# A change to a kernel

A Trainium2 kernel in raw Bass. Each change is traced through the code before it is run; then its result is given, and at the end why.

## The inputs

The reference program's inputs, by name, type and shape:

~~~text
L0_attn_x: float32 [8, 1024, 256]
L0_attn_Wq: float32 [16, 256, 16]
L0_attn_Wk: float32 [16, 256, 16]
L0_attn_Wv: float32 [16, 256, 16]
L0_ffn_Wg: float32 [256, 1024]
L0_ffn_bg: float32 [1024]
L0_ffn_Wu: float32 [256, 1024]
L0_ffn_bu: float32 [1024]
L0_ffn_Wd: float32 [1024, 256]
L0_ffn_bd: float32 [256]
L0_ffn_Wq: float32 [256, 512]
L0_ffn_keys: float32 [4, 64, 2, 64]
L0_ffn_down_embed: float32 [1024, 256]
L0_ffn_up_embed: float32 [1024, 256]
L1_attn_wq: float32 [128, 256]
L1_attn_wk: float32 [128, 256]
L1_attn_wv: float32 [128, 256]
L1_attn_wo: float32 [256, 128]
L1_ffn_Wm: float32 [256, 256]
L1_ffn_bm: float32 [256]
L1_ffn_expert_emb: float32 [32, 16]
L1_ffn_W1: float32 [16, 32, 128]
L1_ffn_b1: float32 [16, 128]
L1_ffn_W2: float32 [16, 128, 32]
L1_ffn_b2: float32 [16, 32]
L1_ffn_Wo: float32 [256, 256]
L1_ffn_bo: float32 [256]
~~~

## The kernel

This version passes the check below. Parts that the changes do not touch are left out, as marked.

~~~python
from contextlib import ExitStack
import numpy as np
import concourse.bass as bass
from concourse import mybir
F32 = mybir.dt.float32
BF16 = mybir.dt.bfloat16
F32R = mybir.dt.float32r
ALU = mybir.AluOpType
ACT = mybir.ActivationFunctionType
AX = mybir.AxisListType
P = 128
D = 256
DC = D // P
T = 1024
KT = T // P
BANK = 512
EPS = 1e-5
FAR = -1e30
def wait(engine, sem, value):
    if not isinstance(value, int) or value > 0:
        engine.wait_ge(sem, value)
# ... lines 22 to 26 left out
            def _(sp):
                for b in range(B):
                    sp.dma_start(X[:, KT * b:KT * (b + 1), :],
                                 x[b].rearrange("(t p) d -> p t d", p=P)).then_inc(loaded[b], 16)
                loads(sp)
            @block.gpsimd
            def _(pool):
                consts(pool)
            @block.vector
            def _(dve):
                for b in range(B):
                    dve.wait_ge(loaded[b], 16)
                    for t in range(KT):
                        tile_stats(nc, X, STATS, KT * b + t)
def tile_stats(nc, X, STATS, t):
    nc.vector.bn_stats(STATS[:, t, :], X[:, t, :])
def ln_scales(nc, STATS, MEAN, RS, tag, loads=None, consts=None):
# ... lines 44 to 50 left out
                def _(sp):
                    loads(sp)
            if consts is not None:
                @block.gpsimd
                def _(pool):
                    consts(pool)
# ... lines 57 to 80 left out
            def _(act):
                act.wait_ge(var_ready, 1)
                nc.scalar.activation(SD, VE, ACT.Sqrt).then_inc(sd_ready, 1)
def causal_attention(nc, x, X, STATS, MEAN, RS, B, Wq, Wk, Wv, ident, identb):
# ... lines 85 to 91 left out
    KR = len(PARTS_Q) * HS
    KW = 62
    KM = KW + 2
    SCALE = 1.0 / float(np.sqrt(D))
# ... lines 96 to 98 left out
    GROUPS = [(g, c, kt) for g in range(2) for c in range(2) for kt in range(4 * (c + 1))]
# ... lines 100 to 118 left out
        at = 6
# ... lines 120 to 141 left out
        total, spent, at, done = sum(w for _, w in pieces), 0.0, 0, 0.0
# ... lines 143 to 155 left out
        n, (g, c, _) = i // NG, GROUPS[i % NG]
# ... lines 157 to 168 left out
    with ExitStack() as ctx:
        def sb(name, shape, dt=F32):
            return ctx.enter_context(nc.sbuf_tensor(name, shape, dt))
        def sem(name):
            return ctx.enter_context(nc.semaphore(name))
# ... lines 174 to 178 left out
        XT = sb("xnT", [P, DC, T])
        V = sb("values", [P, 2, KT, HH * HV + 32 - HV])
        QS = sb("q_stack", [P, 2, NPAIR, T], F32R)
        KS = sb("k_stack", [P, 2, NPAIR, T], F32R)
        PT = sb("probsT", [P, NPT, G, BANK])
        PC = sb("split_parts", [P, 3, 2, BANK], F32R)
        XN = sb("xn", [P, 2, D])
        M2 = sb("maxima", [P, HH, 2 * KT])
        NM = sb("row_max", [P, 2, G * KT])
        MP = sb("max_parts", [G * KT, 2, P], F32R)
        OS = sb("outT", [P, 2, BANK])
        RZ = sb("recip_sum", [P, 4, G])
        WS = [PT[:, 0, i, :].rearrange("p (c f h d) -> p c f d h", c=DC, f=2, h=HH) for i in range(2)]
        ON = OS[:, :, 0:4 * G * HS].rearrange("p a (t j d) -> p a t j d", t=4, j=G)
        F = [ctx.enter_context(nc.psum_tensor(f"front{i}", [P, BANK], F32)) for i in range(3)]
        ST = [ctx.enter_context(nc.psum_tensor(f"scoresT{i}", [P, 2, BANK], F32)) for i in range(2)]
# ... lines 195 to 197 left out
        weights_in = sem("weights_in")
# ... lines 199 to 203 left out
        xn_ready = sem("xn_ready")
        front_done = sem("front_done")
        freed = {False: sem("front_free"), True: sem("front_free_act")}
# ... lines 207 to 216 left out
        pv_done = sem("pv_done")
# ... lines 218 to 247 left out
        block = ctx.enter_context(nc.Block())
# ... lines 249 to 296 left out
        def _(pool):
            for i in MASKED:
                pool.wait_ge(probs_ready, 2 * i + 2)
                at = first_query(*GROUPS[i % NG][1:])
                tile = PT[:, i % NPT, :, at:at + P]
                nc.gpsimd.affine_select(out=tile, in_=tile, compare_op=ALU.is_ge, fill=0.0, base=0,
                                        pattern=[[0, G], [1, P]], channel_multiplier=-1).then_inc(masked, 1)
# ... lines 304 to 312 left out
            def turn_x(k, n, t):
                pe.wait_ge(xn_ready, KT * (n // 2) + t + 1)
                bank_free(k)
                for c in range(DC):
                    mm = nc.tensor.transpose(F[k % 3][:, c * P:(c + 1) * P], XN[:, t % 2, c * P:(c + 1) * P], ident[:, :])
                mm.then_inc(front_done, 1)
# ... lines 319 to 409 left out
            def turn_x(k, n, t):
                act.wait_ge(front_done, k + 1)
                nc.scalar.activation(XT[:, :, t * P:(t + 1) * P], F[k % 3][:, 0:D].rearrange("p (c t) -> p c t", c=DC),
                                     ACT.Copy).then_inc(freed[True], 1)
            def values(k, n, q):
                if q == 0 and n >= 2:
                    act.wait_ge(pv_done, NG * (n - 1))
                act.wait_ge(front_done, k + 1)
                nc.scalar.activation(V[:, n % 2, 4 * q:4 * q + 4, 0:HH * HV].rearrange("p t (h d) -> p t h d", h=HH)[:, :, :, 0:HS],
                                     F[k % 3][:, :].rearrange("p (t h d) -> p t h d", t=4, h=HH), ACT.Copy)\
                  .then_inc(freed[True], 1)
            def project(k, n, u):
                at, uses = (4 * n + u) % 3, (4 * n + u) // 3
                wait(act, parts_stored[at], 16 * 3 * uses)
                act.wait_ge(front_done, k + 1)
                nc.scalar.activation(PC[:, at, 0, :], F[k % 3][:, :], ACT.Copy).then_inc(rounded, 1)
# ... lines 426 to 450 left out
            def norm(b, t):
                at = KT * b + t
                nc.vector.tensor_scalar(XN[:, t % 2, :], X[:, at, :], MEAN[:, at:at + 1], RS[:, at:at + 1],
                                        ALU.subtract, ALU.mult).then_inc(xn_ready, 1)
            def turn_x(k, n, t):
                if t == 0:
                    norm(n // 2, 0)
                    norm(n // 2, 1)
                if t + 2 < KT:
                    dve.wait_ge(front_done, k + 1)
                    norm(n // 2, t + 2)
            def project(k, n, u):
                dve.wait_ge(rounded, SPLITS.index(("p", n, u)) + 1)
                at = (4 * n + u) % 3
                nc.vector.tensor_tensor(PC[:, at, 1, :], F[k % 3][:, :], PC[:, at, 0, :].bitcast(F32), ALU.subtract)\
                  .then_inc(freed[False], 1)
# ... lines 467 to 511 left out
def expert_weights(nc, WQ, KY, DN, loaded, MT, DT, WQT, KB, ident):
    NK, _, H, KD = KY.shape
    NB = DN.shape[1]
# ... lines 515 to 575 left out
def expert_ffn(nc, X, STATS, MEAN, RS, B, Wg, bg, Wu, bu, Wd, bd, Wq, keys, down, up, ident):
    H, NK, _, KD = keys.shape
    NE = down.shape[0]
    NB = NE // P
# ... lines 580 to 583 left out
    TM = TT * P
# ... lines 585 to 587 left out
    with ExitStack() as ctx:
        def sb(name, shape, dt=F32):
            return ctx.enter_context(nc.sbuf_tensor(name, shape, dt))
        def sem(name):
            return ctx.enter_context(nc.semaphore(name))
# ... lines 593 to 601 left out
        XN = sb("xn0", [P, 2, D])
        XT = sb("xnT0", [P, 2, DC, TM])
        SM = sb("sims", [P, 2, TT, 2, H, NK])
        A = sb("pair_sums", [P, H, NE])
        S = sb("expert_weight", [P, TT, NE])
# ... lines 607 to 612 left out
        NMX = sb("neg_max", [P, TT * H])
        RZ = sb("recip_z", [P, TT * H])
        SUM = sb("weight_sum", [P, TT])
# ... lines 616 to 621 left out
        DN = early[:, sizes[2]:sizes[3]].rearrange("p (b d) -> p b d", b=NB)
# ... lines 623 to 643 left out
        weights_in = sem("weights0_in")
        ln_scales(nc, STATS, MEAN, RS, "f0", loads)
        expert_weights(nc, WQ, KY, DN, prep_in, MT, DT, WQT, KB, ident)
        R = [ctx.enter_context(nc.psum_tensor(f"dense{i}", [P, BANK], F32)) for i in range(4)]
        E = [ctx.enter_context(nc.psum_tensor(f"pair_exp{i}", [P, NE], F32)) for i in range(2)]
        biased = sem("biased")
        xn_ready = sem("xn0_ready")
        front_done = sem("front0_done")
        front_free = sem("front0_free")
# ... lines 653 to 666 left out
        w_ready = sem("w_ready")
        out_done = sem("out_done")
        out_free = sem("out_free")
        block = ctx.enter_context(nc.Block())
        def front_at(m, kind, t):
            return 2 * TT * m + TT * kind + t + 1
        def ring(m):
            units = []
# ... lines 675 to 680 left out
        def _(pe):
# ... lines 682 to 693 left out
            def turn_weights(bank, m, t, a):
                pe.wait_ge(s_ready, m + 1)
                for e in range(4):
                    mm = nc.tensor.transpose(bank[:, e * P:(e + 1) * P],
                                             S[:, t, (4 * a + e) * P:(4 * a + e + 1) * P], ident[:, :])
                mm.then_inc(st_done, 1)
            def consumed(unit):
                kind, m, t, a = unit
# ... lines 702 to 705 left out
            def ring_unit(m, j):
                units = ring(m)
# ... lines 708 to 711 left out
                kind, n, t, a = units[j]
# ... lines 713 to 770 left out
            for k in range(4 * TT):
                m, kind, t = k // (2 * TT), k // TT % 2, k % TT
# ... lines 773 to 803 left out
        def _(act):
# ... lines 805 to 826 left out
            def exps(m, t):
# ... lines 828 to 830 left out
                T = TT * m + t
# ... lines 832 to 852 left out
            for m in range(NM):
                units = ring(m)
# ... lines 855 to 863 left out
        def _(dve):
            dve.wait_ge(weights_in, ALL_IN)
            def norm(m, t):
# ... lines 867 to 870 left out
                at = TT * m + t
                nc.vector.tensor_scalar(XN[:, t % 2, :], X[:, at, :], MEAN[:, at:at + 1], RS[:, at:at + 1],
                                        ALU.subtract, ALU.mult).then_inc(xn_ready, 1)
            def top_sims(m, t):
                wait(dve, masked, H * TT * m)
                dve.wait_ge(front_free, front_at(m, 1, t))
# ... lines 877 to 879 left out
            def candidates(m):
                dve.drain()
# ... lines 882 to 884 left out
                dve.drain()
# ... lines 886 to 888 left out
            def less_max(m):
                dve.drain()
                nc.vector.tensor_scalar(NMX[:, :], T8[:, :, 0], -1.0, None, ALU.mult)
                nc.vector.tensor_tensor(TD[:, :, :], T8[:, :, :], T8[:, :, 0:1].to_broadcast([P, TT * H, TOPK]), ALU.subtract)
                dve.drain()
                dve.sem_inc(td_ready, 1)
            def hidden(m, f):
                dve.wait_ge(u_done, FB * m + f + 1)
                dve.wait_ge(dg_free, ND * m + NB + f + 1)
                nc.vector.scalar_tensor_tensor(out=HT[:, f, :], in0=R[2 + f % 2][:, :], scalar=buc[:, f:f + 1],
                                               in1=GS[:, f % 2, :], op0=ALU.add, op1=ALU.mult).then_inc(h_done, 1)
            def top_sum(m):
                dve.wait_ge(e8_ready, m + 1)
                nc.vector.tensor_reduce(RZ[:, :], E8[:, :, :], AX.X, ALU.add)
                dve.drain()
                nc.vector.reciprocal(RZ[:, :], RZ[:, :]).then_inc(rz_ready, 1)
                dve.wait_ge(rz_ready, m + 1)
            def mask(m, t, h):
                T = TT * m + t
                dve.wait_ge(e_ready, H * T + h + 1)
                nc.vector.scalar_tensor_tensor(out=E[h % 2][:, :], in0=A[:, h, :],
                                               scalar=T8[:, H * t + h, TOPK - 1:TOPK], in1=E[h % 2][:, :],
                                               op0=ALU.is_ge, op1=ALU.mult).then_inc(masked, 1)
            def sum_up(m, t, h):
                T = TT * m + t
                dve.wait_ge(masked, H * T + h + 1)
                if h == 1:
                    dve.wait_ge(s_begun, T + 1)
                else:
                    dve.wait_ge(summed, 3 * T + h - 1)
                nc.vector.scalar_tensor_tensor(out=S[:, t, :], in0=E[h % 2][:, :], scalar=RZ[:, H * t + h:H * t + h + 1],
                                               in1=S[:, t, :], op0=ALU.mult, op1=ALU.add,
                                               accum_out=SUM[:, t:t + 1] if h == H - 1 else None).then_inc(summed, 1)
# ... lines 922 to 926 left out
            def rest_to_last(m):
                dve.drain()
                nc.vector.tensor_scalar(SUM[:, :], SUM[:, :], -1.0, float(H), ALU.mult, ALU.add)
                dve.drain()
                nc.vector.tensor_tensor(S[:, :, NE - 1], S[:, :, NE - 1], SUM[:, :], ALU.add).then_inc(s_ready, 1)
            def weigh(m, t, a):
                dve.wait_ge(st_done, 2 * (TT * m + t) + a + 1)
                dve.wait_ge(dg_free, ND * m + NB)
                part = SD[:, 4 * a:4 * a + 4, t * P:(t + 1) * P]
                j = [u[1:] for u in ring(m)].index((m, t, a))
                nc.vector.tensor_tensor(part, R[j % 2][:, :].rearrange("p (e t) -> p e t", e=4), part, ALU.mult)\
                  .then_inc(w_ready, 1)
            def add(m, t):
                if t == 0:
                    dve.wait_ge(biased, m + 1)
                dve.wait_ge(out_done, TT * m + t + 1)
                nc.vector.tensor_tensor(X[:, TT * m + t, :], X[:, TT * m + t, :], R[2 + t % 2][:, 0:D], ALU.add)\
                  .then_inc(out_free, 1)
            def first_half(m):
# ... lines 946 to 948 left out
                for f in range(FB):
# ... lines 950 to 956 left out
                    if m + 2 < NM and f >= FB - 2:
                        norm(m + 2, f - (FB - 2))
            def second_half(m):
# ... lines 960 to 962 left out
                for t in range(TT):
                    weigh(m, t, 0)
                    weigh(m, t, 1)
                    if t:
                        add(m, t - 1)
                    if t == 1 and m + 2 < NM:
                        norm(m + 2, 2)
                        norm(m + 2, 3)
# ... lines 971 to 974 left out
                add(m, TT - 1)
                dve.drain()
                for t in range(TT):
                    tile_stats(nc, X, STATS, TT * m + t)
            for m in range(2):
                for t in range(TT):
                    norm(m, t)
            for t in range(TT):
                top_sims(0, t)
            candidates(0)
            for t in range(TT):
                top_pairs(0, t)
            less_max(0)
            for f in range(FB):
                hidden(0, f)
            top_sum(0)
            for t in range(TT):
                choose(0, t)
            rest_to_last(0)
            for t in range(TT):
                top_sims(1, t)
            candidates(1)
            for t in range(TT):
                top_pairs(1, t)
            less_max(1)
            norm(2, 0)
            norm(2, 1)
            second_half(0)
            for m in range(1, NM):
                first_half(m)
                second_half(m)
def rotation_tables(T, hd):
# ... lines 1007 to 1261 stand in the diff
    G = P // HD
    HC = D // P
    H = G * HC
    TT = 4
    TM = TT * P
    NM = B * KT // TT
    NU = HC * E
    NP = 2 * NU
    HPB = 3
    GE, GGROUPS = 4, 4
    NG = NU // GE
    with ExitStack() as ctx:
        def sb(name, shape, dt=F32):
            return ctx.enter_context(nc.sbuf_tensor(name, shape, dt))
        def sem(name):
            return ctx.enter_context(nc.semaphore(name))
        wm = sb("wm_sb", [P, DC, D])
        wo = sb("wo_sb", [P, HC, D])
        w1s = sb("w1_stack", [P, E, I], F32R)
        w2 = sb("w2_sb", [I, E, HD])
        embd = sb("emb_diag", [P, G, E])
        bmc = sb("bm_col", [P, HC])
        b1c = sb("b1_col", [I, E])
        b2c = sb("b2_col", [P, E])
        bor = sb("bo_rows", [P, D])
        XN = sb("xn2", [P, TT, D])
        XT = sb("xnT2", [P, DC, TM])
        HX = sb("slices", [P, HC, TM])
        PCH = sb("slice_parts", [P, HC, 2, TM], F32R)
        HS = sb("slice_stack", [P, 2, H, TM], F32R)
# ... lines 1292 to 1298 left out
        RZ = sb("gate_recip", [P, TT, H])
# ... lines 1300 to 1304 left out
        HP = [ctx.enter_context(nc.psum_tensor(f"hidden{i}", [P, 2, TM], F32)) for i in range(HPB)]
        OP = ctx.enter_context(nc.psum_tensor("expert_out", [P, TM], F32))
        MB = ctx.enter_context(nc.psum_tensor("misc_bank", [P, TM], F32))
# ... lines 1308 to 1315 left out
        w1_ready = sem("w1_ready")
        weights_in = sem("weights2_in")
        zeroed = sem("zeroed2")
        xn_ready = sem("xn2_ready")
# ... lines 1320 to 1336 left out
        for j in range(G):
            row = slice(HD * j, HD * (j + 1))
# ... lines 1339 to 1341 left out
        def loads(sp):
            sp.wait_ge(zeroed, 1)
            for dst, src in moves:
                sp.dma_start(dst, src, allow_slow_non_contiguous=True).then_inc(weights_in, 16)
        def consts(pool):
            nc.gpsimd.memset(embd[:, :, :], 0.0).then_inc(zeroed, 1)
        ln_scales(nc, STATS, MEAN, RS, "f1", loads, consts)
        block = ctx.enter_context(nc.Block())
        FRONT = [("n", 0), ("n", 1), ("x", 0), ("x", 1), ("x", 2), ("x", 3), ("h", 0), ("s", 0), ("h", 1), ("s", 1),
                 ("l", 0), ("m", 0), ("m", 1), ("d", 0), ("r", 0), ("k", 0), ("w", 0), ("g", 0)]
        ON_PE = "xhlg"
        FRONT_AT = dict(zip((0, 1, 2, 3, 4, 5, 6, 7, 8, 9, 10, 11, 12, 13, 18, 19, 20, 22), FRONT))
# ... lines 1354 to 1362 left out
        @block.sync
        def _(sp):
            def store_slices(m, par, c):
                sp.wait_ge(slices_ready, HC * m + c + 1)
                sp.dma_start(slice_d[par, :, c * P:(c + 1) * P, :].rearrange("s r t -> r s t"),
                             PCH[:, c, :, :].bitcast(F32)).then_inc(slices_stored[c], 16)
            def load_slices(m, par, c, s):
# ... lines 1370 to 1373 left out
            def store_gates(m, par):
                sp.wait_ge(misc_free, before(m) + 1)
                sp.dma_start(gate_d[par], GTS[:, :]).then_inc(gates_stored, 16)
# ... lines 1377 to 1410 left out
        def _(pe):
            pe.sem_inc(o_done, 2)
            pe.wait_ge(weights_in, ALL_IN)
            def turn_x(m, t, k):
                pe.wait_ge(xn_ready, TT * m + t + 1)
                pe.wait_ge(misc_free, k + 1)
                for c in range(DC):
                    mm = nc.tensor.transpose(MB[:, c * P:(c + 1) * P], XN[:, t, c * P:(c + 1) * P], ident[:, :])
                mm.then_inc(misc_done, 1)
            def project(m, h, k):
                pe.wait_ge(misc_free, k + 1)
                for c in range(DC):
                    mm = nc.tensor.matmul(MB[:, :], wm[:, c, h * P:(h + 1) * P], XT[:, c, :],
                                          start=(c == 0), stop=(c == DC - 1))
                mm.then_inc(misc_done, 1)
# ... lines 1426 to 1469 left out
            front = {"x": turn_x, "h": project, "l": logits, "g": turn_gates}
# ... lines 1471 to 1544 left out
        def _(dve):
# ... lines 1546 to 1548 left out
            def norm(m, half, _):
                for t in range(2 * half, 2 * half + 2):
                    nc.vector.tensor_scalar(XN[:, t, :], X[:, TT * m + t, :], MEAN[:, TT * m + t:TT * m + t + 1],
                                            RS[:, TT * m + t:TT * m + t + 1], ALU.subtract, ALU.mult).then_inc(xn_ready, 1)
            def turn_x(m, t, k):
                dve.wait_ge(misc_done, k + 1)
                nc.vector.tensor_copy(XT[:, :, t * P:(t + 1) * P], MB[:, 0:D].rearrange("p (c t) -> p c t", c=DC))\
                  .then_inc(misc_free, 1)
            def project(m, h, k):
                dve.wait_ge(misc_done, k + 1)
                wait(dve, slices_stored[h], 16 * m)
                nc.vector.tensor_scalar(HX[:, h, :], MB[:, :], bmc[:, h:h + 1], None, ALU.add)
                nc.vector.tensor_scalar(PCH[:, h, 0, :], MB[:, :], bmc[:, h:h + 1], None, ALU.add)\
                  .then_inc(misc_free, 1)
# ... lines 1563 to 1617 left out
            front = {"n": norm, "x": turn_x, "h": project, "s": split, "l": logits, "m": maxima, "d": less_max,
# ... lines 1619 to 1665 left out
def program(nc, a, out):
    B = a["L0_attn_x"].shape[0]
    NT = B * KT
    with ExitStack() as ctx:
        X = ctx.enter_context(nc.sbuf_tensor("x_tiles", [P, NT, D], F32))
        MEAN = ctx.enter_context(nc.sbuf_tensor("ln_mean", [P, NT], F32))
        RS = ctx.enter_context(nc.sbuf_tensor("ln_rstd", [P, NT], F32))
        STATS = ctx.enter_context(nc.sbuf_tensor("ln_stats", [P, NT, 6], F32))
        ident = ctx.enter_context(nc.sbuf_tensor("ident", [P, P], F32))
# ... lines 1675 to 1710 left out
~~~

## The check

Each version is built for the chip and then run in the instruction-level simulator with its race detector on. The run must end, and the outputs must be finite and agree with the reference within bounds. A version can fail by a data race, a semaphore race, a deadlock, NaN or inf, wrong values, a read of memory that it has not written, or a refusal by the build. The simulator fills memory that was never written with NaN and refuses most reads of bytes that still belong to an earlier tile.

## Change 1, to the kernel above

~~~diff
--- before.py
+++ after.py
@@ -1007,255 +1007,356 @@
     inv_freq = (1.0 / np.float32(10000.0) ** (np.arange(0, hd, 2, dtype=np.float32) / np.float32(hd))).astype(np.float32)
     ang = np.maximum(np.arange(T, dtype=np.float32) - 1, 0)[None, :] * inv_freq[:, None]
     cos, sin = np.cos(ang), np.sin(ang)
-    return (np.concatenate([cos, cos]).astype(np.float32), np.concatenate([-sin, sin]).astype(np.float32))
+    root = float(hd) ** -0.25
+    return ((root * np.concatenate([cos, cos])).astype(np.float32), (root * np.concatenate([-sin, sin])).astype(np.float32))
 def rotary_attention(nc, X, STATS, MEAN, RS, B, Wq, Wk, Wv, Wo, cos_d, sin_d, ident):
     HD = Wq.shape[0]
-    SCALE = 1.0 / float(np.sqrt(HD))
-    UNITS = [("x", t) for t in range(KT)] + [("v", 0), ("r", 0, 0, 0), ("v", 1)] + \
-            [("r", side, q, swapped) for side in range(2) for q in range(2) for swapped in range(2)][1:]
-    UPB = len(UNITS)
-    UNITS_AT = [range(0, 4), range(4, 8), range(8, 9), range(9, 11), range(11, 13), range(13, 14),
-                range(14, 16), range(16, 17), range(17, 18), range(0), range(0)]
+    half = HD // 2
+    NT = B * KT
+    GROUPS = [(4 * g, 4) for g in range(NT // 4 - 1)] + [(NT - 4, 2), (NT - 2, 1), (NT - 1, 1)]
+    GROUP_OF = [g for g, (_, size) in enumerate(GROUPS) for _ in range(size)]
+    PV_AT = {start + size + 1: g for g, (start, size) in enumerate(GROUPS)}
+    FRONT_FIRST = [("x", 0), ("x", 1), ("k", 0), ("q", 0), ("x", 2), ("x", 3), ("k", 1), ("q", 1)]
+    FRONT_AT = {0: [("x", 0), ("x", 1)], 2: [("k", 0), ("q", 0)], 3: [("v", 0)],
+                4: [("x", 2), ("x", 3)], 6: [("k", 1), ("q", 1)], 7: [("v", 1)]}
+    SIDES = "qk"
+    R_ORDER = [("k", 0), ("q", 0), ("k", 1), ("q", 1)]
+    def front_units(n):
+        b, t = divmod(n, KT)
+        units = [("v", 0, t)] if n < 2 else []
+        if b + 1 < B:
+            units = units + [(kind, b + 1, i) for kind, i in FRONT_AT.get(t, [])]
+        return units
+    def y_units(n):
+        if n - 1 not in PV_AT:
+            return []
+        start, size = GROUPS[PV_AT[n - 1]]
+        return [("y", start + i, min(2, size - i)) for i in range(0, size, 2)]
+    def turn_units(n):
+        return [("t", n - 1, i) for i in range(2)] if 1 <= n <= NT else []
+    STEPS = NT + 3
+    RING = [(kind, 0, i) for kind, i in FRONT_FIRST]
+    for n in range(STEPS):
+        RING = RING + y_units(n) + front_units(n) + turn_units(n)
+    PLACE = {unit: j for j, unit in enumerate(RING)}
     with ExitStack() as ctx:
         def sb(name, shape, dt=F32):
             return ctx.enter_context(nc.sbuf_tensor(name, shape, dt))
         def sem(name):
             return ctx.enter_context(nc.semaphore(name))
         RAW = sb("w_raw", [P, 4, D])
-        WT = sb("w_turned", [P, 5, DC, HD])
+        WT = sb("w_turned", [P, 3, DC, HD])
         WOT = sb("woT", [HD, D])
         COS = sb("cos_sb", [HD, T])
         SIN = sb("sin_sb", [HD, T])
-        XN = sb("xn1", [P, KT, D])
+        XN = sb("xn1", [P, 2, 2, D])
         XT = sb("xnT1", [P, DC, T])
-        QR = sb("q_turned", [HD, 2, T])
-        KR = sb("k_turned", [HD, 2, T])
-        RC = sb("rot_cos_part", [HD, BANK])
-        RSN = sb("rot_sin_part", [HD, BANK])
+        QK = sb("turned_qk", [HD, 2, 2, T])
+        RC = sb("rot_cos_part", [HD, 2, BANK])
+        SW = sb("swapped_part", [HD, 2, BANK])
         V = sb("values1", [P, 2, KT, HD])
         PQ = sb("probs", [P, 2, T])
-        PT = sb("probsT1", [P, 2, KT, P])
-        OT = sb("outT1", [HD, 2, P])
-        MX = sb("row_max1", [P, 2, 2])
-        NB = sb("neg_max1", [P, 2])
-        ZS = sb("row_sum", [P, 4])
-        RZ = sb("recip_sum1", [P, 4])
-        F = [ctx.enter_context(nc.psum_tensor(f"front1_{i}", [P, BANK], F32)) for i in range(2)]
-        SC = ctx.enter_context(nc.psum_tensor("scores1", [P, T], F32))
-        TP = ctx.enter_context(nc.psum_tensor("turned1", [P, KT, P], F32))
+        PT = sb("probsT1", [P, 2, KT, 4 * P])
+        OT = sb("outT1", [HD, 2, 4 * P])
+        NMX = sb("neg_max1", [P, 2])
+        ZS = sb("row_sum", [P, KT])
+        RZ = sb("recip_sum1", [P, KT])
+        R = [ctx.enter_context(nc.psum_tensor(f"ring1_{i}", [P, BANK], F32)) for i in range(3)]
+        SC = [ctx.enter_context(nc.psum_tensor(f"scores1_{i}", [P, T], F32)) for i in range(2)]
         OP = ctx.enter_context(nc.psum_tensor("pv1", [P, BANK], F32))
-        YP = ctx.enter_context(nc.psum_tensor("proj1", [P, BANK], F32))
-        weights_in = sem("weights1_in")
-        front_done = sem("front1_done")
-        front_free = sem("front1_free")
+        w_in = [sem(f"weight1_{n}_in") for n in "qkvo"]
+        rot_in = sem("rotation_in")
+        w_done = sem("w1_done")
+        w_ready = sem("w1_ready")
         xn_ready = sem("xn1_ready")
+        x_done = sem("x1_done")
+        xt_ready = sem("xt1_ready")
+        r_done = sem("r1_done")
+        rc_ready = sem("rc1_ready")
+        sw_ready = sem("sw1_ready")
+        sin_ready = sem("sin1_ready")
+        rope_ready = sem("rope1_ready")
+        v_done = sem("v1_done")
+        v_ready = sem("v1_ready")
         scores_done = sem("scores1_done")
         max_ready = sem("max1_ready")
         exp_done = sem("exp1_done")
-        turned_done = sem("turned1_done")
-        turned_act = sem("turned1_act")
-        turned_dve = sem("turned1_dve")
+        t_done = sem("t1_done")
+        pt_ready = sem("pt1_ready")
         pv_done = sem("pv1_done")
         ot_ready = sem("ot1_ready")
-        out_done = sem("out1_done")
+        y_done = sem("y1_done")
+        recip_ready = sem("recip1_ready")
         x_added = sem("x1_added")
         def loads(sp):
             for i, w in enumerate((Wq, Wk, Wv)):
-                sp.dma_start(RAW[0:HD, i, :], w).then_inc(weights_in, 16)
+                sp.dma_start(RAW[0:HD, i, :], w).then_inc(w_in[i], 16)
             sp.dma_start(RAW[:, 3, :].rearrange("p (a h) -> p a h", a=2), Wo.rearrange("(a p) h -> p a h", p=P))\
-              .then_inc(weights_in, 16)
-            sp.dma_start(COS[:, :], cos_d).then_inc(weights_in, 16)
-            sp.dma_start(SIN[:, :], sin_d).then_inc(weights_in, 16)
+              .then_inc(w_in[3], 16)
+            sp.dma_start(COS[:, :], cos_d).then_inc(rot_in, 16)
+            sp.dma_start(SIN[:, :], sin_d).then_inc(rot_in, 16)
         ln_scales(nc, STATS, MEAN, RS, "a1", loads)
         block = ctx.enter_context(nc.Block())
+        def bank_of(unit):
+            return R[PLACE[unit] % 3]
+        def x_count(b, i):
+            return 4 * b + i + 1
+        def r_count(kind, b, i):
+            return 4 * b + R_ORDER.index((kind, i)) + 1
+        def v_count(b, i):
+            return 2 * b + i + 1
+        def y_count(start):
+            return sum((size + 1) // 2 for s, size in GROUPS if s + size <= start) + \
+                (start - GROUPS[GROUP_OF[start]][0]) // 2 + 1
         @block.tensor
         def _(pe):
-            pe.sem_inc(turned_done, 2)
-            pe.sem_inc(pv_done, 2)
-            pe.sem_inc(out_done, 2)
-            pe.wait_ge(weights_in, 16 * 6)
+            def freed(unit):
+                if PLACE[unit] < 3:
+                    pe.wait_ge(w_ready, 4)
+                    return
+                kind, b, i = RING[PLACE[unit] - 3]
+                if kind == "x":
+                    pe.wait_ge(xt_ready, x_count(b, i))
+                elif kind in SIDES:
+                    pe.wait_ge(sw_ready, 2 * r_count(kind, b, i))
+                elif kind == "v":
+                    pe.wait_ge(v_ready, v_count(b, i))
+                elif kind == "t":
+                    pe.wait_ge(pt_ready, 2 * b + i + 1)
+                else:
+                    pe.wait_ge(x_added, b + i)
+            def turn_x(unit):
+                _, b, i = unit
+                freed(unit)
+                pe.wait_ge(xn_ready, x_count(b, i))
+                for k in range(2):
+                    for c in range(DC):
+                        mm = nc.tensor.transpose(bank_of(unit)[:, (DC * k + c) * P:(DC * k + c + 1) * P],
+                                                 XN[:, i % 2, k, c * P:(c + 1) * P], ident[:, :])
+                mm.then_inc(x_done, 1)
+            def project(unit):
+                kind, b, i = unit
+                freed(unit)
+                pe.wait_ge(xt_ready, x_count(b, 2 * i + 1))
+                for c in range(DC):
+                    mm = nc.tensor.matmul(bank_of(unit)[:, :], WT[:, SIDES.index(kind), c, :],
+                                          XT[:, c, i * BANK:(i + 1) * BANK], start=(c == 0), stop=(c == DC - 1))
+                mm.then_inc(r_done, 1)
+            def values(unit):
+                _, b, i = unit
+                freed(unit)
+                pe.wait_ge(xt_ready, x_count(b, 2 * i + 1))
+                for t in range(4):
+                    for c in range(DC):
+                        mm = nc.tensor.matmul(bank_of(unit)[:, t * P:(t + 1) * P],
+                                              XT[:, c, (4 * i + t) * P:(4 * i + t + 1) * P], WT[:, 2, c, :],
+                                              start=(c == 0), stop=(c == DC - 1))
+                mm.then_inc(v_done, 1)
+            def front(unit):
+                if unit[0] == "x":
+                    turn_x(unit)
+                elif unit[0] == "v":
+                    values(unit)
+                else:
+                    project(unit)
+            def scores(n):
+                b, t = divmod(n, KT)
+                pe.wait_ge(rope_ready, r_count("q", b, t // 4))
+                wait(pe, exp_done, n - 1)
+                for q in range(2):
+                    pe.wait_ge(rope_ready, r_count("k", b, q))
+                    mm = nc.tensor.matmul(SC[n % 2][:, q * BANK:(q + 1) * BANK], QK[:, 0, b % 2, t * P:(t + 1) * P],
+                                          QK[:, 1, b % 2, q * BANK:(q + 1) * BANK], start=True, stop=True)
+                mm.then_inc(scores_done, 1)
+            def turn_probs(unit):
+                _, n, i = unit
+                freed(unit)
+                pe.wait_ge(exp_done, n + 1)
+                for k in range(4):
+                    mm = nc.tensor.transpose(bank_of(unit)[:, k * P:(k + 1) * P],
+                                             PQ[:, n % 2, (4 * i + k) * P:(4 * i + k + 1) * P], ident[:, :])
+                mm.then_inc(t_done, 1)
+            def weighted_values(g):
+                start, size = GROUPS[g]
+                b = start // KT
+                pe.wait_ge(pt_ready, 2 * (start + size))
+                pe.wait_ge(v_ready, v_count(b, 1))
+                wait(pe, ot_ready, g)
+                for k in range(KT):
+                    mm = nc.tensor.matmul(OP[:, 0:size * P], V[:, b % 2, k, :], PT[:, g % 2, k, 0:size * P],
+                                          start=(k == 0), stop=(k == KT - 1))
+                mm.then_inc(pv_done, 1)
+            def out_projection(unit):
+                _, start, size = unit
+                g = GROUP_OF[start]
+                freed(unit)
+                pe.wait_ge(ot_ready, g + 1)
+                for i in range(size):
+                    at = start + i - GROUPS[g][0]
+                    mm = nc.tensor.matmul(bank_of(unit)[:, i * D:(i + 1) * D], OT[:, g % 2, at * P:(at + 1) * P],
+                                          WOT[:, :], start=True, stop=True)
+                mm.then_inc(y_done, 1)
             for i in range(4):
-                pe.wait_ge(front_free, i + 1)
+                pe.wait_ge(w_in[i], 16)
+                wait(pe, w_ready, i - 1)
                 for c in range(DC):
-                    mm = nc.tensor.transpose(F[i % 2][:, c * P:(c + 1) * P], RAW[:, i, c * P:(c + 1) * P], ident[:, :])
-                mm.then_inc(front_done, 1)
-            pe.wait_ge(front_free, 4 + 2)
-            def fill(b, u):
-                k = 4 + UPB * b + u
-                kind = UNITS[u][0]
-                bank = F[u % 2]
+                    mm = nc.tensor.transpose(R[i % 2][:, c * P:(c + 1) * P], RAW[:, i, c * P:(c + 1) * P], ident[:, :])
+                mm.then_inc(w_done, 1)
+            for kind, i in FRONT_FIRST:
+                front((kind, 0, i))
+            for n in range(STEPS):
+                if n < NT:
+                    scores(n)
+                for unit in y_units(n):
+                    out_projection(unit)
+                for unit in front_units(n):
+                    front(unit)
+                if n in PV_AT:
+                    weighted_values(PV_AT[n])
+                for unit in turn_units(n):
+                    turn_probs(unit)
+        @block.gpsimd
+        def _(pool):
+            def norm(b, i):
+                wait(pool, x_done, x_count(b, i) - 2)
+                for k in range(2):
+                    at = KT * b + 2 * i + k
+                    op = nc.gpsimd.tensor_scalar(XN[:, i % 2, k, :], X[:, at, :], MEAN[:, at:at + 1], RS[:, at:at + 1],
+                                                 ALU.subtract, ALU.mult)
+                op.then_inc(xn_ready, 1)
+            def rotate(kind, b, i):
+                n = r_count(kind, b, i)
+                tok = slice(i * BANK, (i + 1) * BANK)
+                pool.wait_ge(sw_ready, 2 * n)
+                nc.gpsimd.tensor_tensor(SW[:, n % 2, :], SW[:, n % 2, :], SIN[:, tok], ALU.mult).then_inc(sin_ready, 1)
+                pool.wait_ge(sin_ready, n)
+                pool.wait_ge(rc_ready, n)
+                nc.gpsimd.tensor_tensor(QK[:, SIDES.index(kind), b % 2, tok], RC[:, n % 2, :], SW[:, n % 2, :], ALU.add)\
+                  .then_inc(rope_ready, 1)
+            pool.wait_ge(rot_in, 32)
+            for i in range(2):
+                norm(0, i)
+            for kind, i in FRONT_FIRST[2:]:
                 if kind == "x":
-                    pe.wait_ge(xn_ready, KT * b + UNITS[u][1] + 1)
-                if u == KT:
-                    pe.wait_ge(front_free, k + 2)
-                pe.wait_ge(front_free, k + 1)
-                if kind == "x":
-                    t = UNITS[u][1]
-                    for c in range(DC):
-                        mm = nc.tensor.transpose(bank[:, c * P:(c + 1) * P], XN[:, t, c * P:(c + 1) * P], ident[:, :])
-                elif kind == "v":
-                    i = UNITS[u][1]
-                    for t in range(4):
-                        for c in range(DC):
-                            mm = nc.tensor.matmul(bank[:, t * P:(t + 1) * P],
-                                                  XT[:, c, (4 * i + t) * P:(4 * i + t + 1) * P], WT[:, 4, c, :],
-                                                  start=(c == 0), stop=(c == DC - 1))
+                    norm(0, i)
                 else:
-                    _, side, q, swapped = UNITS[u]
-                    for c in range(DC):
-                        mm = nc.tensor.matmul(bank[:, :], WT[:, 2 * side + swapped, c, :],
-                                              XT[:, c, q * BANK:(q + 1) * BANK], start=(c == 0), stop=(c == DC - 1))
-                mm.then_inc(front_done, 1)
-            def tiles(b, par, last):
-                pe.wait_ge(front_free, 4 + UPB * (b + 1) + 2)
-                for t in range(KT + 2):
-                    n = KT * b + t
-                    if t < KT:
-                        pe.wait_ge(exp_done, n + 1)
-                        for q in range(2):
-                            nc.tensor.matmul(SC[:, q * BANK:(q + 1) * BANK], QR[:, par, t * P:(t + 1) * P],
-                                             KR[:, par, q * BANK:(q + 1) * BANK], start=True, stop=True)\
-                              .then_inc(scores_done, 1)
-                    if 1 <= t <= KT:
-                        pe.wait_ge(exp_done, n + 1)
-                        pe.wait_ge(turned_act, n)
-                        pe.wait_ge(turned_dve, n)
-                        for k in range(KT):
-                            mm = nc.tensor.transpose(TP[:, k, :], PQ[:, (t - 1) % 2, k * P:(k + 1) * P], ident[:, :])
-                        mm.then_inc(turned_done, 1)
-                    if t >= 2:
-                        pe.wait_ge(ot_ready, n)
-                        pe.wait_ge(x_added, n - 1)
-                        nc.tensor.matmul(YP[:, 0:D], OT[:, t % 2, :], WOT[:, :], start=True, stop=True)\
-                          .then_inc(out_done, 1)
-                    if 1 <= t <= KT:
-                        pe.wait_ge(turned_act, n + 1)
-                        pe.wait_ge(turned_dve, n + 1)
-                        pe.wait_ge(ot_ready, n)
-                        for k in range(KT):
-                            mm = nc.tensor.matmul(OP[:, 0:P], V[:, par, k, :], PT[:, (t - 1) % 2, k, :],
-                                                  start=(k == 0), stop=(k == KT - 1))
-                        mm.then_inc(pv_done, 1)
-                    if not last:
-                        for u in UNITS_AT[t]:
-                            fill(b + 1, u)
-            for u in range(UPB):
-                fill(0, u)
-            if B > 2:
-                with pe.Fori(0, B // 2 - 1) as i:
-                    tiles(2 * i, 0, False)
-                    tiles(2 * i + 1, 1, False)
-            tiles(B - 2, 0, False)
-            tiles(B - 1, 1, True)
+                    rotate(kind, 0, i)
+            for n in range(NT):
+                for kind, b, i in front_units(n):
+                    if kind == "x":
+                        norm(b, i)
+                    elif kind in SIDES:
+                        rotate(kind, b, i)
         @block.scalar
         def _(act):
-            act.sem_inc(exp_done, 1)
-            act.sem_inc(turned_act, 1)
-            act.sem_inc(ot_ready, 1)
-            with act.Fori(0, B) as b:
-                for t in range(KT + 1):
-                    n = KT * b + t
-                    if t >= 1:
-                        act.wait_ge(turned_done, n + 2)
-                        act.wait_ge(pv_done, n)
-                        nc.scalar.activation(PT[:, (t - 1) % 2, 0:KT // 2, :], TP[:, 0:KT // 2, :], ACT.Copy)\
-                           .then_inc(turned_act, 1)
-                    if t < KT:
-                        act.wait_ge(max_ready, n + 1)
-                        act.wait_ge(turned_done, n + 1)
-                        nc.scalar.activation(PQ[:, t % 2, :], SC[:, :], ACT.Exp, bias=NB[:, t % 2:t % 2 + 1],
-                                             scale=SCALE, accum_out=ZS[:, t % 4:t % 4 + 1]).then_inc(exp_done, 1)
-                    if t >= 1:
-                        act.wait_ge(pv_done, n + 2)
-                        act.wait_ge(out_done, n)
-                        nc.scalar.activation(OT[:, (t - 1) % 2, :], OP[:, 0:P], ACT.Copy).then_inc(ot_ready, 1)
+            def swap(kind, b, i):
+                n = r_count(kind, b, i)
+                bank = bank_of((kind, b, i))
+                act.wait_ge(rc_ready, n)
+                wait(act, rope_ready, n - 2)
+                nc.scalar.activation(SW[0:half, n % 2, :], bank[half:HD, :], ACT.Copy).then_inc(sw_ready, 1)
+                nc.scalar.activation(SW[half:HD, n % 2, :], bank[0:half, :], ACT.Copy).then_inc(sw_ready, 1)
+            def exps(n):
+                act.wait_ge(max_ready, n + 1)
+                wait(act, t_done, 2 * (n - 1))
+                nc.scalar.activation(PQ[:, n % 2, :], SC[n % 2][:, :], ACT.Exp, bias=NMX[:, n % 2:n % 2 + 1],
+                                     accum_out=ZS[:, n % KT:n % KT + 1]).then_inc(exp_done, 1)
+            def keep_turned(unit):
+                _, n, i = unit
+                g = GROUP_OF[n]
+                at = n - GROUPS[g][0]
+                act.wait_ge(t_done, 2 * n + i + 1)
+                wait(act, pv_done, g - 1)
+                nc.scalar.activation(PT[:, g % 2, 4 * i:4 * i + 4, at * P:(at + 1) * P],
+                                     bank_of(unit)[:, :].rearrange("p (k q) -> p k q", k=4), ACT.Copy)\
+                  .then_inc(pt_ready, 1)
+            def keep_product(g):
+                size = GROUPS[g][1]
+                act.wait_ge(pv_done, g + 1)
+                wait(act, y_done, y_count(GROUPS[g - 2][0] + GROUPS[g - 2][1] - 1) if g >= 2 else 0)
+                nc.scalar.activation(OT[:, g % 2, 0:size * P], OP[:, 0:size * P], ACT.Copy).then_inc(ot_ready, 1)
+            for kind, i in FRONT_FIRST:
+                if kind in SIDES:
+                    swap(kind, 0, i)
+            for n in range(STEPS):
+                for unit in front_units(n):
+                    if unit[0] in SIDES:
+                        swap(*unit)
+                if n < NT:
+                    exps(n)
+                if n in PV_AT:
+                    keep_product(PV_AT[n])
+                for unit in turn_units(n):
+                    keep_turned(unit)
         @block.vector
         def _(dve):
-            dve.sem_inc(front_free, 2)
-            dve.sem_inc(turned_dve, 1)
-            dve.sem_inc(x_added, 1)
-            dve.wait_ge(weights_in, 16 * 6)
-            half = HD // 2
+            def turn_weights(i):
+                dve.wait_ge(w_done, i + 1)
+                src = R[i % 2][:, 0:D]
+                if i < 2:
+                    nc.vector.tensor_copy(WT[:, i, :, 0:half], src.rearrange("p (c h two) -> p c h two", c=DC, two=2)[:, :, :, 0])
+                    nc.vector.tensor_copy(WT[:, i, :, half:HD], src.rearrange("p (c h two) -> p c h two", c=DC, two=2)[:, :, :, 1])\
+                      .then_inc(w_ready, 1)
+                else:
+                    dst = WT[:, 2, :, :] if i == 2 else WOT[:, :].rearrange("p (c h) -> p c h", c=DC)
+                    nc.vector.tensor_copy(dst, src.rearrange("p (c h) -> p c h", c=DC)).then_inc(w_ready, 1)
+            def keep_x(b, i):
+                dve.wait_ge(x_done, x_count(b, i))
+                nc.vector.tensor_copy(XT[:, :, 2 * i * P:2 * (i + 1) * P].rearrange("p c (k t) -> p k c t", k=2),
+                                      bank_of(("x", b, i))[:, :].rearrange("p (k c t) -> p k c t", k=2, c=DC))\
+                  .then_inc(xt_ready, 1)
+            def cosine(kind, b, i):
+                n = r_count(kind, b, i)
+                dve.wait_ge(r_done, n)
+                wait(dve, rope_ready, n - 2)
+                nc.vector.tensor_tensor(RC[:, n % 2, :], bank_of((kind, b, i))[:, :], COS[:, i * BANK:(i + 1) * BANK],
+                                        ALU.mult).then_inc(rc_ready, 1)
+            def keep_values(b, i):
+                dve.wait_ge(v_done, v_count(b, i))
+                nc.vector.tensor_copy(V[:, b % 2, 4 * i:4 * i + 4, :],
+                                      bank_of(("v", b, i))[:, :].rearrange("p (t h) -> p t h", t=4)).then_inc(v_ready, 1)
+            def front(unit):
+                if unit[0] == "x":
+                    keep_x(*unit[1:])
+                elif unit[0] == "v":
+                    keep_values(*unit[1:])
+                else:
+                    cosine(*unit)
+            def row_max(n):
+                dve.wait_ge(scores_done, n + 1)
+                nc.vector.tensor_reduce(NMX[:, n % 2:n % 2 + 1], SC[n % 2][:, :], AX.X, ALU.max, negate=True)\
+                  .then_inc(max_ready, 1)
+            def add(unit):
+                _, start, size = unit
+                z = slice(start % KT, start % KT + size)
+                dve.wait_ge(exp_done, start + size)
+                nc.vector.reciprocal(RZ[:, z], ZS[:, z]).then_inc(recip_ready, 1)
+                dve.wait_ge(y_done, y_count(start))
+                dve.wait_ge(recip_ready, y_count(start))
+                for i in range(size):
+                    n = start + i
+                    nc.vector.scalar_tensor_tensor(out=X[:, n, :], in0=bank_of(unit)[:, i * D:(i + 1) * D],
+                                                   scalar=RZ[:, n % KT:n % KT + 1], in1=X[:, n, :],
+                                                   op0=ALU.mult, op1=ALU.add).then_inc(x_added, 1)
+            def stats(unit):
+                _, start, size = unit
+                for n in range(start, start + size):
+                    dve.wait_ge(x_added, n + 1)
+                    tile_stats(nc, X, STATS, n)
             for i in range(4):
-                dve.wait_ge(front_done, i + 1)
-                if i < 2:
-                    src = F[i % 2][:, 0:D].rearrange("p (c h two) -> p c h two", c=DC, two=2)
-                    nc.vector.tensor_copy(WT[:, 2 * i, :, 0:half], src[:, :, :, 0])
-                    nc.vector.tensor_copy(WT[:, 2 * i, :, half:HD], src[:, :, :, 1])
-                    nc.vector.tensor_copy(WT[:, 2 * i + 1, :, 0:half], src[:, :, :, 1])
-                    nc.vector.tensor_copy(WT[:, 2 * i + 1, :, half:HD], src[:, :, :, 0]).then_inc(front_free, 1)
-                else:
-                    dst = WT[:, 4, :, :] if i == 2 else WOT[:, :].rearrange("p (c h) -> p c h", c=2)
-                    nc.vector.tensor_copy(dst, F[i % 2][:, 0:D].rearrange("p (c h) -> p c h", c=DC)).then_inc(front_free, 1)
-            def norm(b, t):
-                nc.vector.tensor_scalar(XN[:, t, :], X[:, KT * b + t, :], MEAN[:, bass.ds(KT * b + t, 1)],
-                                        RS[:, bass.ds(KT * b + t, 1)], ALU.subtract, ALU.mult).then_inc(xn_ready, 1)
-            def empty(b, par, u):
-                dve.wait_ge(front_done, 4 + UPB * b + u + 1)
-                kind = UNITS[u][0]
-                bank = F[u % 2]
-                if kind == "x":
-                    t = UNITS[u][1]
-                    nc.vector.tensor_copy(XT[:, :, t * P:(t + 1) * P],
-                                          bank[:, 0:D].rearrange("p (c t) -> p c t", c=DC)).then_inc(front_free, 1)
-                elif kind == "v":
-                    i = UNITS[u][1]
-                    nc.vector.tensor_copy(V[:, par, 4 * i:4 * i + 4, :], bank[:, :].rearrange("p (t h) -> p t h", t=4))\
-                      .then_inc(front_free, 1)
-                else:
-                    _, side, q, swapped = UNITS[u]
-                    tok = slice(q * BANK, (q + 1) * BANK)
-                    if not swapped:
-                        nc.vector.tensor_tensor(RC[:, :], bank[:, :], COS[:, tok], ALU.mult).then_inc(front_free, 1)
-                    else:
-                        nc.vector.tensor_tensor(RSN[:, :], bank[:, :], SIN[:, tok], ALU.mult)
-                        dve.drain()
-                        nc.vector.tensor_tensor((QR, KR)[side][:, par, tok], RC[:, :], RSN[:, :], ALU.add)\
-                          .then_inc(front_free, 1)
-                        dve.drain()
-            def tiles(b, par, last):
-                for t in range(KT + 2):
-                    n = KT * b + t
-                    if not last:
-                        for u in UNITS_AT[t]:
-                            if u < KT:
-                                norm(b + 1, u)
-                    if t < KT:
-                        for q in range(2):
-                            dve.wait_ge(scores_done, 2 * n + q + 1)
-                            nc.vector.tensor_reduce(MX[:, t % 2, q:q + 1], SC[:, q * BANK:(q + 1) * BANK], AX.X, ALU.max)
-                        dve.drain()
-                        nc.vector.tensor_scalar(NB[:, t % 2:t % 2 + 1], MX[:, t % 2, 0:1], MX[:, t % 2, 1:2], -SCALE,
-                                                ALU.max, ALU.mult).then_inc(max_ready, 1)
-                    if 1 <= t <= KT:
-                        dve.wait_ge(turned_done, n + 2)
-                        dve.wait_ge(pv_done, n)
-                        nc.vector.tensor_copy(PT[:, (t - 1) % 2, KT // 2:KT, :], TP[:, KT // 2:KT, :])\
-                          .then_inc(turned_dve, 1)
-                    if t >= 2:
-                        z = slice((t - 2) % 4, (t - 2) % 4 + 1)
-                        dve.wait_ge(out_done, n + 1)
-                        dve.wait_ge(exp_done, n)
-                        nc.vector.reciprocal(RZ[:, z], ZS[:, z])
-                        dve.drain()
-                        nc.vector.scalar_tensor_tensor(out=X[:, KT * b + (t - 2), :], in0=YP[:, 0:D], scalar=RZ[:, z],
-                                                       in1=X[:, KT * b + (t - 2), :], op0=ALU.mult, op1=ALU.add)\
-                          .then_inc(x_added, 1)
-                        dve.drain()
-                        tile_stats(nc, X, STATS, KT * b + (t - 2))
-                    if not last:
-                        for u in UNITS_AT[t]:
-                            empty(b + 1, 1 - par, u)
-            for t in range(KT):
-                norm(0, t)
-            for u in range(UPB):
-                empty(0, 0, u)
-            if B > 2:
-                with dve.Fori(0, B // 2 - 1) as i:
-                    tiles(2 * i, 0, False)
-                    tiles(2 * i + 1, 1, False)
-            tiles(B - 2, 0, False)
-            tiles(B - 1, 1, True)
+                turn_weights(i)
+            dve.wait_ge(rot_in, 32)
+            for kind, i in FRONT_FIRST:
+                front((kind, 0, i))
+            for n in range(STEPS):
+                if n < NT:
+                    row_max(n)
+                for unit in y_units(n):
+                    add(unit)
+                for unit in front_units(n):
+                    front(unit)
+                for unit in y_units(n):
+                    stats(unit)
 def mixture_ffn(nc, X, STATS, MEAN, RS, B, Wm, bm, emb, W1, b1, W2, b2, Wo, bo, out, ident):
     HD, E = emb.shape
     I = W1.shape[2]
~~~

### Trace

1. Hunks, in order.
- `rotation_tables`: both tables gain the factor `hd ** -0.25`; `SCALE` goes from the exp and the max.
- Schedule: `GROUPS`, `PV_AT`, `RING`, `PLACE` replace `UNITS`; dynamic loops go.
- SBUF: `WT` 5 to 3, `XN` [2,2,D], `QK`, `RC`/`SW` two slots, `PT` 4*P wide, `OT` 4*P, `NMX`, `ZS`/`RZ` of KT.
- PSUM: `R` 3 banks, `SC` 2x2 banks, `OP` 1.
- Semaphores: about 22 new, one named "w1_ready".
- PE, Pool (new norm and rotate), ACT (new swap), DVE all rewritten.

2. Shapes. `bank[:, :]` is filled through `WT[..., :]` of HD columns and read on all P partitions, so HD=128, half=64. PSUM is 3+4+1 = 8 banks, exactly the space. SBUF in KiB: RAW 4, WT 3, WOT 1, COS 4, SIN 4, XN 4, XT 8, QK 16, RC 4, SW 4, V 8, PQ 8, PT 32, OT 4 = 104, against about 79 before. The total needs NT as well, and no full sum is formed here.

3. Arithmetic. q and k each carry hd^-0.25, so their product carries hd^-0.5, the old `SCALE`. `SW[0:half]` takes `bank[half:HD]` and the reverse, equal to the old swapped weight columns. SIN is [-sin, sin], so RC + SW*SIN is the old sum. `WT` 0=q, 1=k, 2=v agrees with `SIDES = "qk"`. `negate=True` gives -max as the exp bias; with scale already folded in, values agree.

4. Weights. PE i=2 reuses R[0] and waits `w_ready` 1; i=3 reuses R[1], waits 2. First ring units x0, x1, k0 have PLACE 0..2 and wait `w_ready` 4, after every copy. RAW is guarded by one semaphore per DMA, and `rot_in` 32 is the full sum of two DMAs. Closed.

5. Ring. Places: x0 0, x1 1, k0 2, q0 3, x2 4, x3 5, k1 6, q1 7, v00 8, x(1,0) 9, x(1,1) 10, v01 11, t(0,0) 12, t(0,1) 13. PE issues y, front, (PV, no ring bank), turn, which is the ring order. x3 waits for k0 through `sw_ready` 2; k1 waits for q0 through 4; x(1,0) waits for k1 through 6; t(0,0) waits for x(1,0) through `xt_ready` 5. For y, `x_added, b + i` is start+size, the tile count of that unit. Each matches its consumer's increments.

6. Do ACT and DVE meet in one R bank? `cosine` reads first, and `swap` has `act.wait_ge(rc_ready, n)`. PE reuses the bank only at `sw_ready` 2n, which follows both. In SC, `exps` waits `max_ready` n+1, and `scores(n)` waits `exp_done` n-1, the exp of n-2. No collision. Writing from partitions 64..127 to 0..63 keeps partition movement in the start address, with a unit partition step.

7. Rope slots. n runs 1, 2, 3, 4 for k0, q0, k1, q1. Swap 3 writes SW[1] after `rope_ready` 1; cosine 3 likewise writes RC[1]. Pool multiplies in place, waits `sin_ready` n, then adds. The Pool-to-Pool read has its semaphore. GpSimd touches only SBUF here. Does `norm`, with its increment on the second of two Pool ops, leave the first uncovered? Both cover the same partitions; the Trainium skill's GPSIMD page has each core begin N+1 only after its share of N, and completion needs all eight cores. So the second's completion covers the first.

8. XN: norm(b,i) waits `x_done` x_count-2, the transposes of the same slot. XT: x(1,0) is kept after `x_done` 5, behind v(0,0) on PE; the tensor page states that matmuls complete in program order. v(0,1) reads tokens 512..1023, while x(1,0) and x(1,1) write 0..511; x(1,2) comes at step 4. Later batches finish v1 at t=7 before the next x0.

9. V and QK. values(b,0) sits at step 8(b-1)+3; the last PV of b-2 is at 8(b-1)+1, ahead of it on PE. Rotation for b begins at 8(b-1)+2, after the scores of b-2, through `r_done`, `rc_ready`, `sw_ready`. Scores t<4 wait rope 4b+2, then 4b+1 and 4b+3; t>=4 waits 4b+4. Pool produces in that order.

10. Groups. Group 0 is tiles 0..3: turned at steps 1..4, PV at 5, y at 6. Tail: sizes 2, 1, 1 have PV at NT-1, NT, NT+1 and y at NT, NT+1, NT+2; `STEPS = NT + 3` includes the last. PV waits `pt_ready` 2*(start+size). PT slot g%2 waits `pv_done` g-1. OT slot waits `y_count` of the last tile of g-2: size 4 gives (3//2)+1 = 2 units, size 2 gives 1, size 1 gives 1. Consistent.

11. ZS has eight slots. Exp of start+8 needs `max_ready` start+9, whose row_max follows the reciprocal at step start+6 on DVE. `recip_ready` y_count(start) covers RZ before its scalar read, one increment per unit. NMX[n%2] is rewritten after `scores_done` n+1, which implies exp n-2 is done. `stats` waits `x_added` n+1. Pool reads X of batch b+1 long before its add, joined through `xn_ready` and the scores chain.

12. Deadlock? Step n: PE scores(n) needs exp n-2; DVE row_max(n) follows; y needs `ot_ready` from ACT step n-1; fronts need banks drained by DVE step n or ACT step n-1; ACT swap needs DVE cosine of step n; exps(n) needs `t_done` 2(n-1), PE step n-1; keep_product needs PV(n), whose PT came at step n-1; turn(n) needs exp n-1. At a y,y,k,q,t0,t1 step, t0 waits the second y's adds and t1 waits swap of k; both precede their need. Pool at step 0 does norm(1,0) after `x_done` 3. No cycle. In the tail no front units remain.

13. PSUM accumulation. `values` opens each 128-column group only after the previous one ended; out projections are single matmuls on disjoint columns. A later clear leaves finished data alone.

14. Name "w1_ready" is also used in `mixture_ffn`. The rotary stack encloses its own semaphores in a separate `ExitStack`. Whether the builder demands unique names is not shown, so no fault rests on it.

15. Weighing: no missing wait, count error or cycle was found. The riskiest new access is the two-engine reading of one R bank in rope, closed by `act.wait_ge(rc_ready, n)` and `sw_ready` 2n. Remaining doubt lies in the unformed space total and the repeated semaphore name. The forecast is a pass.

Verdict before the run: it passes the check (chance of passing: 77 in 100).

### Result

The version passed the check. It also gave the right result on a Trainium2 chip.

## Why change 1 passed

A near version failed with a data race:

~~~text
PsumBankConflict: PSUM bank conflict (core 0): Activation READ(ring1_2) and the earlier DVE READ(ring1_2) both use PSUM bank 2, partitions 64-95, and nothing orders them: the earlier instruction is DVE instruction #3669 and engine Activation is only synchronized with DVE instructions through #3668.
Prior Instruction I-30849 : DVE TensorTensor wait:S[r1_done]>=1 out=[dt.float32@rot_cos_part_set+512:[[1024, 128], [1, 512]]] in=[dt.float32@ring1_2_set:[[512, 128], [1, 512]], dt.float32@cos_sb_set:[[1024, 128], [1, 512]]] op=AluOpType.mult  update:S[rc1_ready]++1
[cut]
~~~

From that version to this one:

~~~diff
--- before.py
+++ after.py
@@ -1119,5 +1119,4 @@
                     pe.wait_ge(xt_ready, x_count(b, i))
                 elif kind in SIDES:
-                    pe.wait_ge(rc_ready, r_count(kind, b, i))
                     pe.wait_ge(sw_ready, 2 * r_count(kind, b, i))
                 elif kind == "v":
@@ -1254,5 +1253,5 @@
                 n = r_count(kind, b, i)
                 bank = bank_of((kind, b, i))
-                act.wait_ge(r_done, n)
+                act.wait_ge(rc_ready, n)
                 wait(act, rope_ready, n - 2)
                 nc.scalar.activation(SW[0:half, n % 2, :], bank[half:HD, :], ACT.Copy).then_inc(sw_ready, 1)
~~~

The riskiest place is a rotary projection bank that two engines read. `cosine` on the Vector engine multiplies `bank_of((kind, b, i))[:, :]` by `COS`, and `swap` on the Scalar engine copies both halves of that same bank. `cosine` waits for `r_done`. `swap` stands behind `act.wait_ge(rc_ready, n)`, which only `cosine` raises, so the reads follow one another.

The near version had `act.wait_ge(r_done, n)` in `swap`, which released both engines on the same projection. Its message names ring1_2 and a DVE TensorTensor with `wait:S[r1_done]>=1`, output at `rot_cos_part_set+512`. That is k0: place 2 in the ring, n = 1, slot 1. The Activation read of partitions 64-95 fits `bank[half:HD, :]`.

Two reads of one bank by different engines are a conflict by the message. The Trainium skill's PSUM page says the same: reads against reads are included, per bank and 32-partition quadrant, so disjoint bytes would not help. With the new wait, `sw_ready` at 2n also implies that the cosine product is done. The extra `rc_ready` wait in `freed` could therefore go without exposing the bank to the next matmul. The near version was not run on a chip, while this version gave the right result there.

The trace in hindsight. Step 6 decided it: it asked whether both engines meet in one ring bank and closed this with `act.wait_ge(rc_ready, n)`, the line that the near version lacks. It also showed that `sw_ready` at 2n covers both readers. One count is off. Step 1 says "about 22 new" semaphores; the diff adds 20, four in `w_in` and sixteen others, and nothing rests on it. The ring places, tail groups and rope counts of steps 5, 9 and 10 recount correctly. The result settles the two doubts left open in steps 2 and 14: the space total that was not formed, and the name "w1_ready" used in two functions. The one about the name rested on a fact not printed.

To carry over. When a change makes a second engine read a PSUM bank and quadrant that another engine also reads, check that the second reader's wait implies the first read, as a wait on the first reader's own increment does, and not only the producer's write. Then check that the wait which frees the bank implies both reads.
